# A change to a kernel

A Trainium2 kernel in raw Bass for eight cores. Each change is traced through the code before it is run; then its result is given, and at the end why.

## The inputs

From the reference program:

~~~python
kernel_name = 'mk_sandwich_d1_jaxref_1024_7175d4'
def setup_inputs(seed: int = 0):
    np.random.seed(seed)
    _w = jnp.asarray
    def _L0_attn_setup():
        import jax, jax.numpy as jnp
        import numpy as np
        D_MODEL = 1024
        NUM_HEADS = 16
        SEG = 512
        DIL = 4
        HEAD_DIM = D_MODEL // NUM_HEADS
        key = jax.random.key(seed)
        ks = jax.random.split(key, 5)
        B, S = (4, 4096)
        sc = D_MODEL ** (-0.5)
        def w(k):
            return jax.random.normal(k, (D_MODEL, D_MODEL), jnp.float32) * sc
        z = jnp.zeros((D_MODEL,), jnp.float32)
        return {'x': jax.random.normal(ks[0], (B, S, D_MODEL), jnp.float32), 'Wq': w(ks[1]), 'bq': z, 'Wk': w(ks[2]), 'bk': z, 'Wv': w(ks[3]), 'bv': z, 'Wo': w(ks[4]), 'bo': z}
    _L0_attn_in = _L0_attn_setup()
    def _L0_ffn_setup():
        import jax, jax.numpy as jnp
        import numpy as np
        DIM = 1024
        HIDDEN = 3072
        SCALE = 1.0 / 127.0
        def _dequant(w_int, dtype):
            return w_int.astype(dtype) * jnp.asarray(SCALE, dtype)
        key = jax.random.key(seed)
        k_x, k_g, k_u, k_d = jax.random.split(key, 4)
        x = jax.random.normal(k_x, (4, 2048, DIM), dtype=jnp.float32)
        w_gate = jax.random.randint(k_g, (HIDDEN, DIM), -127, 128, dtype=jnp.int32)
        w_up = jax.random.randint(k_u, (HIDDEN, DIM), -127, 128, dtype=jnp.int32)
        w_down = jax.random.randint(k_d, (DIM, HIDDEN), -127, 128, dtype=jnp.int32)
        return {'x': x, 'w_gate': w_gate, 'w_up': w_up, 'w_down': w_down}
    _L0_ffn_in = _L0_ffn_setup()
    _d = {
        "L0_attn_x": _L0_attn_in["x"],
        "L0_attn_Wq": _L0_attn_in["Wq"],
        "L0_attn_bq": _L0_attn_in["bq"],
        "L0_attn_Wk": _L0_attn_in["Wk"],
        "L0_attn_bk": _L0_attn_in["bk"],
        "L0_attn_Wv": _L0_attn_in["Wv"],
        "L0_attn_bv": _L0_attn_in["bv"],
        "L0_attn_Wo": _L0_attn_in["Wo"],
        "L0_attn_bo": _L0_attn_in["bo"],
        "L0_ffn_w_gate": _L0_ffn_in["w_gate"],
        "L0_ffn_w_up": _L0_ffn_in["w_up"],
        "L0_ffn_w_down": _L0_ffn_in["w_down"],
    }
    _x0 = _d["L0_attn_x"]
    _d["L0_attn_x"] = jax.random.normal(jax.random.fold_in(jax.random.key(seed), 1), (32, 2048, 1024), dtype=_x0.dtype)
    del _x0
    return _d
~~~

## The kernel

This version passes the check below. Parts that the changes do not touch are left out, as marked.

~~~python
import contextlib
import numpy as np
import ml_dtypes
import concourse.bass as bass
import concourse.mybir as mybir
from concourse.bass_utils import run_bass_kernel_spmd
F32 = mybir.dt.float32
BF16 = mybir.dt.bfloat16
I32 = mybir.dt.int32
AF = mybir.ActivationFunctionType
ALU = mybir.AluOpType
AX = mybir.AxisListType
BFNP = ml_dtypes.bfloat16
D = 1024
HID = 3072
KC = 8
HCN = 24
# ... lines 18 to 24 left out
ST = 4
# ... lines 26 to 42 left out
def build_nc(units=UNITS):
# ... lines 44 to 56 left out
    with contextlib.ExitStack() as ctx:
# ... lines 58 to 63 left out
        x0 = E(nc.sbuf_tensor("x0", [128, 4 * D], F32))
# ... lines 65 to 68 left out
        with contextlib.ExitStack() as pctx:
            stage = pctx.enter_context(nc.sbuf_tensor("stage", [128, 2 * D], BF16))
        uw = E(nc.sbuf_tensor("uw", [128, 2 * 512], F32))
# ... lines 72 to 81 left out
        with contextlib.ExitStack() as pctx:
            gux = pctx.enter_context(nc.sbuf_tensor("gux", [128, RING * 2 * D], BF16))
            x1 = pctx.enter_context(nc.sbuf_tensor("x1", [128, 4 * D], F32))
# ... lines 85 to 113 left out
        d_t1 = [sem(f"dt1{j}") for j in range(4)]
        d_t3 = [sem(f"dt3{j}") for j in range(4)]
# ... lines 116 to 119 left out
        t_w = sem("tw")
        t_t = sem("tt")
        t_g = sem("tg")
        t_gu = sem("tgu")
        t_b = sem("tb")
# ... lines 125 to 182 left out
        def sum_no(m, i):
            return 5 * ORDER.index(m) + i
        def staged(n):
            return (gu[:, 8 * D:9 * D], xs[:, 4 * D:5 * D], stage[:, 0:D], stage[:, D:2 * D])[n % 4]
        def sums_stored(n):
            return [(d_ks[b], 16 * len(range(b, n, 4))) for b in range(4) if b < n]
        def turn(a, third, j):
            return 8 * third + 4 * a + j
# ... lines 191 to 193 left out
            return pa[1] if a > ST else pa[1 + ch] if a < 2 else pa[1 - ch]
        def v_bank(a, ch):
            return pa[0] if a > ST else pf[ch] if a < 2 else pa[2 - ch]
        def s_bank(a, ch):
            return pa[2 - ch] if a > ST else pa[3 * ch] if a < 2 else pa[2 + ch]
        def o_bank(a, i):
            return pa[(2 + i) % 3] if a > ST else pa[i % 4]
        def att(i, a, ch):
            t, o = (h, 18 + 2 * i + ch) if a < 2 else (xh, 2 * i + ch)
            return t[:, 512 * o:512 * o + 512]
        def st(c, w=1):
            return stats[:, c:c + w]
        def xrow(u, j):
            return (x1 if u == 1 else x0)[:, D * j:D * j + D]
# ... lines 208 to 220 stand in the diff
        def half(t, i):
            return t[:, 512 * i:512 * i + 512]
        def xT_cols(t, j):
            return t[:].rearrange("p (c s) -> p c s", s=512)[:, :, 128 * j:128 * j + 128]
        def landed(n):
            return sum(1 for m in range(n + 1) if slot(m) == slot(n) and cast(m) == cast(n))
        def stores(n):
            return sum(1 for m in range(n + 1) if slot(m) == slot(n) and keeps(m))
        def block_no(p, m, i):
            return BLOCKS * (GROUPS * (p - ST) + m) + i
        def block_slot(n):
            o = D * (n % SLOTS)
            return gu[:, o:o + D]
        def quarter(n, i):
# ... lines 235 to 237 left out
        def gu_done(p):
            return (t_gu, HCN * (p + 1)) if p < ST else (t_b, block_no(p + 1, 0, 0))
# ... lines 240 to 243 left out
        def xh_slot(j):
            return xh[:, D * j:D * j + D]
# ... lines 246 to 262 left out
        def product_no(p, s, n):
            return 14 * (p - 1) + 7 * s + SUBS[s].index(n) + 1
# ... lines 265 to 276 left out
        def h_sum_no(p, s, b, n):
            before_p = sum(5 * len(batches(u)) + 5 for u in range(1, p))
            return before_p + 5 * (len(batches(p)) if s else b) + H_SUMS[s].index(n) + 1
# ... lines 280 to 283 left out
        def h_extra(n, pairs):
            return hx[:].rearrange("p (n q t) -> p n q t", n=3, t=128)[:, (3, 1, 2).index(n), pairs, :]
# ... lines 286 to 289 left out
        def w_extra(n, pairs):
            return wx[:].rearrange("p (n q d) -> p n q d", n=3, d=512)[:, (1, 6, 7).index(n), pairs, :]
# ... lines 292 to 300 left out
        with nc.Block() as block:
            @block.sync
            def _(eng):
                def load_x(u, j):
                    b, s = rows(u, j)
                    eng.dma_start(out=xrow(u, j), in_=x_d[b, s, :]).then_inc(x_sem(u, j), 16)
# ... lines 307 to 309 left out
                def after_x1(u, j):
                    eng.wait_ge(a_x1, 4 * u + j + 1)
# ... lines 312 to 315 left out
                def load_gu(n):
                    eng.wait_ge(t_gu, before(n) + 1)
# ... lines 318 to 320 left out
                    if m is not None:
                        eng.wait_ge(d_kd[m], 32)
                        eng.wait_ge(v_ks, 5 * ORDER.index(m) + 5)
                    eng.wait_ge(d_st[slot(n % HCN)], 16)
                    eng.dma_start(out=gu_slot(n), in_=scr_gu[n % HCN - 16]).then_inc(d_gu[slot(n)], 16)
                def keep_gu(n):
                    eng.wait_ge(d_gi[slot(n)], 16 * landed(n))
                    eng.dma_start(out=scr_gu[n - 16], in_=gu_slot(n)).then_inc(d_st[slot(n)], 16)
# ... lines 329 to 339 left out
                def load_block(p, m, i):
                    n = block_no(p, m, i)
                    if n >= SLOTS:
                        eng.wait_ge(t_b, n - SLOTS + 1)
                    elif n // 2 < RING:
                        eng.wait_ge(t_gu, HCN * ST - 6 + n // 2 + 1)
                    else:
                        for done in sums_stored(5 * GROUPS):
                            eng.wait_ge(*done)
                    if p == ST:
                        eng.wait_ge(d_st[slot(16 + m)], 16)
                        eng.wait_ge(d_kd[m], 32)
                        for done in sums_stored(sum_no(m, 5)):
                            eng.wait_ge(*done)
                    if i in (3, 7):
                        src = scr_gu[m, :, 0:D] if i == 3 else scr_gu[m, :, D:2 * D]
                    else:
                        src = scr_s[m, {0: 1, 1: 2, 2: 0, 4: 3, 5: 5, 6: 4, 8: 6}[i]]
                    eng.dma_start(out=block_slot(n), in_=src).then_inc(d_b[n % SLOTS], 16)
# ... lines 359 to 379 stand in the diff
                        if ST <= a < units:
                            for i in range(3):
                                load_block(a, *divmod(3 * k + i, BLOCKS))
                        elif a < units:
                            if not cast(HCN * a + k):
                                load_gu(HCN * a + k)
                            for m in PAIRS[a]:
                                if k == 2 * m + 3:
                                    keep_quarters(a, m)
                                if k == 2 * m + 5:
                                    keep_sums(m)
                        if k in (1, 2) and a > ST and a + 1 < units:
                            after_x1(a + 1, k + 1)
                            load_x(a, k + 1)
                        if k == 2 and 2 <= a < units:
                            for j in range(4):
# ... lines 396 to 406 stand in the diff
            def _(eng):
                chain = 0
                def load_proj(r, i):
                    eng.dma_start(out=wqkv[:, 2048 * i:2048 * i + 2048], in_=wqkv_d[r, i]).then_inc(d_q[i], 16)
                def load_wo(r):
                    eng.dma_start(out=wo[:], in_=wo_d[r]).then_inc(d_wo, 16)
                def load_gu(n):
                    if before(n) is not None:
                        eng.wait_ge(t_gu, before(n) + 1)
                        if stores(before(n)):
                            eng.wait_ge(d_st[slot(n)], 16 * stores(before(n)))
                        m = pair_of(before(n))
                        if m is not None:
                            eng.wait_ge(d_kd[m], 32)
                            eng.wait_ge(v_ks, 5 * ORDER.index(m) + 5)
# ... lines 422 to 433 left out
                def l1(a, j, w):
                    eng.wait_ge(v_l1, 4 * a + j + w)
                    if a:
                        eng.wait_ge(a_x1, 4 * (a - 1) + j + w)
                    rstd(MV1 + 2 * j, VE1 + j, R1 + j, w, EPS)
                    eng.tensor_scalar(
                        st(T1 + j, w), stats[:, MV1 + 2 * j:MV1 + 2 * j + 2 * w:2], -1.0, None, ALU.mult).then_inc(g_ch, 1)
                    step()
                    eng.tensor_tensor(st(NM1 + j, w), st(T1 + j, w), st(R1 + j, w), ALU.mult).then_inc(g_l1, w)
# ... lines 443 to 483 left out
                l1(0, 0, 1)
                l1(0, 1, 1)
                eng.wait_ge(d_x[0][3], 16)
                load_proj(0, 0)
                l1(0, 2, 1)
                load_proj(0, 1)
                l1(0, 3, 1)
                load_proj(0, 2)
# ... lines 492 to 494 left out
                if units > 1:
                    l1(1, 0, 2)
                    l1(1, 2, 2)
# ... lines 498 to 511 left out
                    if k in (12, 15, 18, 21):
                        load_wd(8 + k // 3)
                    if k == 19 and units > 1:
                        l2(1, 0, 4)
                for k in range(16, HCN):
                    load_wd(k)
                for p in range(units):
                    a = p + 1
                    more = a < units
                    ints = [k for k in range(HCN) if more and cast(HCN * a + k)]
                    reload = a % 4 == 3 and a + 1 < units
                    if p >= ST and p + 2 < units:
                        l1(p + 2, 0, 2)
                        l1(p + 2, 2, 2)
# ... lines 526 to 532 stand in the diff
                        l2(a, 2, 2)
                        for j in range(4):
                            l3(a, j, 1)
                    if 0 < p < ST and more:
                        l2(a, 0, 4)
# ... lines 538 to 569 stand in the diff
                    i = turn(a, third, j)
                    if third:
                        eng.wait_ge(a_x3, 4 * a + j + 1)
                    else:
                        eng.wait_ge(a_x1, 4 * a + j + 1)
                    if i < 12:
                        if i >= 6:
                            eng.wait_ge(a_cp, i - 5)
                        elif i >= 2:
                            eng.wait_ge(v_cp, i - 1)
                        dst = pt[i % 2]
                    else:
                        eng.wait_ge(v_wo, 16)
                        dst = pt[2 + j]
                    for c in range(KC):
                        ins = eng.transpose(dst[:, 128 * c:128 * c + 128], xh_slot(j)[:, 128 * c:128 * c + 128], ident[:])
                    ins.then_inc(t_t, 1)
# ... lines 587 to 592 left out
                def proj_q(a, ch):
                    if ch == 0:
                        if a == 0:
                            eng.wait_ge(v_cp, 4)
                        elif a == 1:
                            eng.wait_ge(a_cp, 4)
                        else:
                            for j in range(4):
                                eng.wait_ge(d_t1[j], 16 * (a - 1))
# ... lines 602 to 612 left out
                def proj_k(a, ch):
                    if a > ST and ch == 1:
                        eng.wait_ge(v_qk, 2 * a + 1)
                    elif a >= 2 and ch == 1:
# ... lines 617 to 619 left out
                def proj_v(a, ch):
# ... lines 621 to 625 left out
                    elif a >= 2 and ch == 1:
# ... lines 627 to 636 left out
                def out_proj(a, j):
# ... lines 638 to 641 left out
                    for hf in range(2):
# ... lines 643 to 652 left out
                        ins.then_inc(t_w, 1)
                def gate_up(p, k):
# ... lines 655 to 658 left out
                    if k == 0:
                        if p == 0:
                            eng.wait_ge(a_cp, 4 * min(units, 2))
                        elif p == 1:
                            eng.wait_ge(v_cp, 8)
                        else:
                            for j in range(4):
                                eng.wait_ge(d_t3[j], 16 * (p - 1))
# ... lines 667 to 670 left out
                    elif p == 1:
                        eng.wait_ge(v_y, 6 + 2 * k)
                    elif p and k == 0:
                        eng.wait_ge(a_y, y_no(p - 1, 4))
                        eng.wait_ge(v_d, comb_no(p - 1, 1, 3))
                    elif p:
# ... lines 677 to 684 left out
                    ins.then_inc(t_gu, 1)
                def sums_of(p, m, i, bank, rhs):
                    n = block_no(p, m, i)
# ... lines 688 to 696 left out
                    ins.then_inc(t_b, 1)
                def plain_half(p, m, i, bank):
                    n = block_no(p, m, i)
# ... lines 700 to 704 left out
                    ins.then_inc(t_b, 1)
# ... lines 706 to 775 left out
                def product(p, s, n, b, first):
                    pairs = [*range(7), 8, 9, 10, 7, 11] if p >= ST else range(HP)
                    for i, q in enumerate(pairs):
# ... lines 779 to 783 left out
                        ins = eng.matmul(
                            sub_bank(p, s, b)[:], left, right, start=(first and i == 0), stop=(i == HP - 1),
# ... lines 786 to 899 left out
            def _(eng):
# ... lines 901 to 911 left out
                def ln1(a, j):
                    eng.wait_ge(x_sem(a, j), 16 * x_here(a))
                    if a:
                        eng.wait_ge(g_l1, 4 * (a - 1) + j + 1)
                    row_stats(xrow(a, j), MV1 + 2 * j, v_l1)
                def turn_evict(a, third, j):
                    i = turn(a, third, j)
                    eng.wait_ge(t_t, i + 1)
                    if third:
                        eng.wait_ge(t_gu, HCN * a)
# ... lines 922 to 949 left out
                def wo_half(a, i):
# ... lines 951 to 954 left out
                    eng.wait_ge(t_w, 8 * a + i + 1)
# ... lines 956 to 976 left out
                def h_mul(p, k):
                    n = HCN * p + k
                    eng.wait_ge(a_si, n + 1)
                    eng.wait_ge(t_gu, n + 1)
                    if p:
                        eng.wait_ge(*h_free(p))
                    eng.tensor_mul(half(h, k), half(silu, k % 2), pf[2 * (k % 2) + 1][:]).then_inc(v_h, 1)
                def quarter_sum(a, m, i):
                    n0 = HCN * a + 2 * m
                    a11, a12, a21, a22 = [quarter(n0 + c, hf) for c in range(2) for hf in range(2)]
                    x0, x1, op = [
                        (a11, a22, ALU.add), (a21, a22, ALU.add), (a11, a12, ALU.add),
                        (a21, a11, ALU.subtract), (a22, a12, ALU.subtract)][i]
                    for n in (n0, n0 + 1):
                        eng.wait_ge(d_gi[slot(n)], 16 * landed(n))
# ... lines 992 to 997 stand in the diff
                    t = xT3[:].rearrange("p (c s) -> p c s", s=512)
                    b11, b12, b21, b22 = [t[:, c:c + 4, o:o + 256] for c in (0, 4) for o in (0, 256)]
                    for j in range(4):
                        eng.wait_ge(d_t3[j], 16 * (a - 1))
                    if a == ST:
                        for done in sums_stored(5 * GROUPS):
                            eng.wait_ge(*done)
                    for i, (x0, x1, op) in enumerate([
                            (b11, b22, ALU.add), (b12, b22, ALU.subtract), (b21, b11, ALU.subtract),
                            (b11, b12, ALU.add), (b21, b22, ALU.add)]):
                        eng.tensor_tensor(
                            xs_sum(i).rearrange("p (c s) -> p c s", s=256), x0, x1, op).then_inc(v_xs, 1)
                def u_of(p, m):
                    eng.wait_ge(t_b, block_no(p, m, 2) + 1)
# ... lines 1012 to 1017 left out
                def c22_of(p, m):
                    eng.wait_ge(t_b, block_no(p, m, 6) + 1)
# ... lines 1020 to 1024 left out
                def c11_of(p, m):
                    eng.wait_ge(t_b, block_no(p, m, 8) + 1)
# ... lines 1027 to 1034 left out
                    eng.tensor_mul(half(h, 2 * m + 1)[:, 0:256], silu[:, 768:1024], pR[:, 256:512]).then_inc(v_h, 1)
                def mul_plain(p, m):
                    eng.wait_ge(a_si, h_done(p, m, 1))
                    eng.wait_ge(t_b, block_no(p, m, 7) + 1)
                    eng.tensor_mul(half(h, 16 + m), silu[:, 0:512], pf[1][:]).then_inc(v_h, 1)
                def mul22(p, m):
                    eng.wait_ge(a_si, h_done(p, m, 4))
                    eng.tensor_mul(half(h, 2 * m + 1)[:, 256:512], silu[:, 512:768], uw[:, 256:512]).then_inc(v_h, 1)
                def mul11(p, m):
                    eng.wait_ge(a_si, h_done(p, m, 5))
                    eng.tensor_mul(half(h, 2 * m)[:, 0:256], silu[:, 768:1024], uw[:, 768:1024]).then_inc(v_h, 1)
                def groups(p):
                    a = p + 1
                    more = a < units
# ... lines 1049 to 1056 stand in the diff
                        if more:
                            if m == 1:
                                sub_max(a, 0)
                            if m == 2:
                                sub_max(a, 1)
                                attn(a, 0)
                            if m == 3:
                                attn(a, 1)
                            if m == 4:
                                for i in (2, 3):
                                    wo_half(a, i)
                            if m == 5:
                                wo_half(a, 6)
                                wo_half(a, 7)
# ... lines 1071 to 1111 left out
                def ln4_apply(j):
                    eng.wait_ge(g_l4, j + 1)
                    eng.tensor_scalar(
                        y_row(0, j), y_row(0, j), st(R4 + j), st(B4 + j), ALU.mult, ALU.add).then_inc(v_t, 1)
                def w_sum(n, q):
                    pairs = slice(q, q + 2)
                    x0, x1, op = {
# ... lines 1119 to 1121 left out
                    eng.tensor_tensor(dst, w_part(x0, pairs), w_part(x1, pairs), op).then_inc(v_ws, 1)
                def h_sum(s, n, pairs):
                    x0, x1, op = {
# ... lines 1125 to 1127 left out
                    eng.tensor_tensor(dst, h_part(x0, s, pairs), h_part(x1, s, pairs), op).then_inc(v_e, 1)
# ... lines 1129 to 1158 left out
                def comb_c11(p, s):
# ... lines 1160 to 1163 left out
                    if s == 0:
                        x0, x1, op = half(uw, 1), sub_bank(p, s, "Q")[:], ALU.subtract
                    else:
                        x0, x1, op = sub_bank(p, s, "X")[:], half(uw, 0), ALU.add
                    eng.tensor_tensor(y_row(p, s)[:, 0:512], x0, x1, op).then_inc(v_d, 1)
                def comb_c22(p, s):
                    eng.wait_ge(t_m, product_no(p, s, 6))
                    eng.wait_ge(*y_free(p, s + 2))
                    if s == 0:
                        x0, x1, op = sub_bank(p, s, "X")[:], half(uw, 0), ALU.add
                    else:
                        x0, x1, op = half(uw, 1), sub_bank(p, s, "Q")[:], ALU.subtract
                    eng.tensor_tensor(y_row(p, s + 2)[:, 512:1024], x0, x1, op).then_inc(v_d, 1)
                def downs(p):
                    a = p + 1
                    rest = a < units and p >= ST
                    first_sums(p, len(batches(p)) - 1)
                    if rest:
                        x2(a, 0)
                        ln3(a, 0)
                        x2(a, 1)
                    comb_u(p, 0)
                    if rest:
                        ln3(a, 1)
                        x2(a, 2)
                    comb_w(p, 0)
                    if rest:
# ... lines 1191 to 1214 stand in the diff
                    comb_c22(p, 1)
                    ln4(p, 3)
                eng.memset(st(HALF, 4), -0.5).then_inc(v_one, 1)
                for j in range(4):
                    ln1(0, j)
                for j in range(4):
                    turn_evict(0, 0, j)
                    if units > 1:
                        ln1(1, j)
                eng.wait_ge(d_c, 32)
                qk_mul(0, 0)
                qk_mul(0, 1)
                sub_max(0, 0)
                sub_max(0, 1)
# ... lines 1229 to 1248 left out
                for p in range(units):
# ... lines 1250 to 1256 left out
                    for k in range(HCN):
                        h_mul(p, k)
                        for m in PAIRS.get(p, ()):
                            late = k - max(0, 2 * m - 1)
                            if 0 <= late < 3:
                                for i in range(2 * late, min(5, 2 * late + 2)):
                                    quarter_sum(p, m, i)
                        if k == 1 and p == 1:
                            ln4_apply(3)
                        if k == 0 and p == 1:
                            ln4(0, 3)
                            for i in range(4):
                                eng.wait_ge(d_st[RING + i], 16)
                                eng.wait_ge(d_s[i], 32)
                            eng.wait_ge(a_x3, 8)
                        if p == 1:
                            for i in (2 * k, 2 * k + 1) if 2 * k < len(W_SUMS) * HP // 2 else ():
# ... lines 1274 to 1281 stand in the diff
                            qk_mul(a, 0)
                        if p and k == 4:
                            qk_mul(a, 1)
                        k += early
                        if k == 5:
                            sub_max(a, 0)
                            sub_max(a, 1)
                        if k == 7:
                            attn(a, 0)
                        if k == 8:
                            attn(a, 1)
                        if 10 <= k < 14:
                            wo_evict(a, k - 10)
                        if 11 <= k < 15:
# ... lines 1296 to 1298 left out
                        if k == 17:
                            x2(a, 1)
                        if k == 18:
                            ln3(a, 0)
                        if k == 19:
                            x2(a, 2)
                        if k == 20:
                            ln3(a, 1)
                        if k == 21:
                            x2(a, 3)
                        if k == 22:
                            ln3(a, 2)
                        if k == 23:
                            ln3(a, 3)
# ... lines 1313 to 1321 stand in the diff
                    y_evict(2)
                    y_evict(3)
                    ln4(0, 1)
                    if more:
                        for j in range(4):
                            turn_evict(1, 1, j)
                    ln4_apply(0)
                    ln4_apply(1)
                    y_evict(4)
                    y_evict(5)
                    ln4(0, 2)
                    y_evict(6)
                    y_evict(7)
                    ln4_apply(2)
                    if not more:
                        ln4(0, 3)
                        ln4_apply(3)
            @block.scalar
            def _(eng):
                def x1_apply(a, j):
# ... lines 1342 to 1359 stand in the diff
                    eng.wait_ge(g_l3, 4 * a + j + 1)
                    if a == 0:
                        eng.wait_ge(t_t, turn(min(units - 1, 1), 0, j) + 1)
                    if a == 1:
# ... lines 1364 to 1370 stand in the diff
                def turn_evict(a, third, j):
                    i = turn(a, third, j)
                    eng.wait_ge(t_t, i + 1)
                    if not third:
                        eng.wait_ge(t_v, 2 * a)
                    eng.activation(
                        xT_cols(xT3 if third else xT1, j), pt[i % 2][:].rearrange("p (c s) -> p c s", s=128),
                        AF.Copy).then_inc(a_cp, 1)
                def x1_turn(a, j):
                    eng.wait_ge(a_x1, 4 * a + j + 1)
                    eng.wait_ge(t_v, 2 * a)
                    eng.dma_start_transpose(out=xT_cols(xT1, j), in_=x1_slot(a, j)).then_inc(d_t1[j], 16)
                def x3_turn(a, j):
                    eng.wait_ge(a_x3, 4 * a + j + 1)
                    eng.wait_ge(*gu_done(a - 1))
                    eng.dma_start_transpose(out=xT_cols(xT3, j), in_=xh_slot(j)).then_inc(d_t3[j], 16)
# ... lines 1387 to 1392 left out
                def v_evict(a, ch):
                    eng.wait_ge(t_v, 2 * a + ch + 1)
                    if a:
                        eng.wait_ge(t_w, 8 * a)
# ... lines 1397 to 1409 left out
                def m2_copy(p, m):
                    g = GROUPS * (p - ST) + m
                    eng.wait_ge(t_b, block_no(p, m, 1) + 1)
# ... lines 1413 to 1420 left out
                def silu_part(p, m, i):
                    g = GROUPS * (p - ST) + m
                    at = block_no(p, m, 0) + 1
                    if i == 1:
                        dst, src = silu[:, 0:512], pf[0][:]
                        eng.wait_ge(t_b, at + 3)
                        eng.wait_ge(v_h, h_done(p, m - 1, 3) if g else h_done(ST - 1))
                    if i == 2:
                        dst, src = silu[:, 512:768], pQ[:, 0:256]
                        eng.wait_ge(t_b, at + 4)
                        eng.wait_ge(v_h, h_done(p, m - 1, 4) if g else h_done(ST - 1))
                    if i == 3:
                        dst, src = silu[:, 768:1024], pR[:, 0:256]
                        eng.wait_ge(t_b, at + 5)
# ... lines 1435 to 1444 left out
                def x1(a, j):
                    if a < units:
                        x1_apply(a, j)
                        x1_turn(a, j)
                def groups(p):
                    a = p + 1
                    more = a < units
                    nxt = p + 2 < units
                    for m in range(GROUPS):
                        m2_copy(p, m)
                        if more and m == 2:
                            exps(a, 0)
                        if more and m == 3:
                            exps(a, 1)
                        if m == 0:
                            ln4_apply(p - 1, 1)
                        silu_part(p, m, 1)
                        if m == 0:
                            ln4_apply(p - 1, 3)
                        if more and m == 1:
                            q_evict(a, 1)
                        silu_part(p, m, 2)
                        silu_part(p, m, 3)
                        if more and m == 0:
# ... lines 1469 to 1475 stand in the diff
                            v_evict(a, 0)
                        if nxt and 2 <= m < 6:
                            x1_apply(p + 2, m - 2)
                        silu_part(p, m, 5)
                def r_copy(p, s):
                    eng.wait_ge(t_m, product_no(p, s, 2 if s == 0 else 5))
                    if s:
                        eng.wait_ge(v_d, comb_no(p, 0, 5))
                    elif p >= ST:
                        eng.wait_ge(v_h, h_done(p, GROUPS - 1, 4))
                    else:
                        for done in sums_stored(5 * len([m for u in PAIRS if u <= p for m in PAIRS[u]])):
                            eng.wait_ge(*done)
                    if s == 0 and 1 < p < ST:
                        eng.wait_ge(v_d, comb_no(p - 1, 1, 5))
                    eng.activation(half(uw, 0), sub_bank(p, s, "R")[:], AF.Copy).then_inc(a_dc, 1)
                def c12_evict(p, s):
                    eng.wait_ge(t_m, product_no(p, s, 5 if s == 0 else 3))
                    if s:
                        eng.wait_ge(v_d, comb_no(p, 1, 3))
                    if p + 1 < units:
                        eng.wait_ge(v_x2, 4 * (p + 1) + 4)
                    if s == 0:
                        eng.wait_ge(*y_free(p, s))
                    eng.activation(
                        y_row(p, s)[:, 512:1024], sub_bank(p, s, "Q" if s == 0 else "R")[:], AF.Copy).then_inc(a_y, 1)
                def c21_evict(p, s):
                    eng.wait_ge(t_m, product_no(p, s, 4 if s == 0 else 2))
                    if s == 0:
                        eng.wait_ge(v_d, comb_no(p, 0, 3))
                    eng.wait_ge(*y_free(p, s + 2))
                    eng.activation(
                        y_row(p, s + 2)[:, 0:512], sub_bank(p, s, "R" if s == 0 else "Q")[:], AF.Copy).then_inc(a_y, 1)
                def ln4_apply(p, j):
                    eng.wait_ge(g_l4, 4 * p + place(p, j) + 1)
                    eng.activation(
                        y_row(p, j), y_row(p, j), AF.Identity, bias=st(B4 + j), scale=st(R4 + j)).then_inc(a_t, 1)
                def x3(a, j):
                    if a < units:
                        x3_apply(a, j)
# ... lines 1516 to 1538 stand in the diff
                eng.dma_start(out=blk[:], in_=c_blk[:, :]).then_inc(d_c, 16)
                eng.dma_start(out=bqkv[:], in_=bqkv_d[:, :]).then_inc(d_c, 16)
                eng.wait_ge(v_one, 1)
                eng.activation(st(T4, 4), st(HALF, 4), AF.Exp)
                for j in range(4):
                    x1_apply(0, j)
                eng.dma_start(out=bo[:], in_=bo_d.broadcast_to([128, D])).then_inc(d_bo, 16)
                eng.wait_ge(d_c, 32)
                q_evict(0, 0)
                q_evict(0, 1)
                if units > 1:
                    x1_apply(1, 0)
                    x1_apply(1, 1)
                v_evict(0, 0)
# ... lines 1553 to 1562 left out
                x3_apply(0, 0)
                if units > 1:
                    v_evict(1, 0)
                x3_apply(0, 1)
# ... lines 1567 to 1570 left out
                x3_apply(0, 2)
                turn_evict(0, 1, 2)
                x3_apply(0, 3)
                turn_evict(0, 1, 3)
                for p in range(units):
                    a = p + 1
                    more = a < units
                    nxt = a + 1 < units
                    if p >= ST:
                        groups(p)
                        downs(p)
                        continue
                    for k in range(HCN):
                        silu_g(p, k)
                        if k == 0 and p > 1:
# ... lines 1586 to 1593 stand in the diff
                            v_evict(a, 0)
                            q_evict(a, 1)
                        if more and p and k == 4:
                            v_evict(a, 1)
                        if more and k == (6 if p else 2):
                            exps(a, 0)
                            exps(a, 1)
                    if p:
                        downs(p)
                        continue
                    if more:
                        for j in range(4):
                            x3_apply(a, j)
                    for j in range(4):
                        x1(a + 1, j)
                if units > 1:
                    ln4_apply(units - 1, 1)
                    ln4_apply(units - 1, 3)
# ... lines 1612 to 1651 left out
~~~

## The check

Each version is built for the chip and then run in the instruction-level simulator with its race detector on. The run must end, and the outputs must be finite and agree with the reference within bounds. A version can fail by a data race, a semaphore race, a deadlock, NaN or inf, wrong values, a read of memory that it has not written, or a refusal by the build. The simulator fills memory that was never written with NaN and refuses most reads of bytes that still belong to an earlier tile. The race detector takes semaphore waits and drains, with what follows from them, as order. Queue order serves between TensorE's matmuls and transposes, except in the row-tile case below; on another engine it does not order a compute instruction's write after an earlier compute instruction's read, whatever the distance. It also counts as data races, when nothing orders them, two engines on one PSUM bank and 32-partition quadrant, reads included; two matmuls from different row tiles of one tiling mode into one bank and quadrant; and two Pool instructions in which different Q7 cores both read or both write the same 16 partitions, the cores being counted from each operand's start partition. A wait on an engine's compute instruction covers its earlier compute instructions. Most reads of SBUF or PSUM bytes last written under another tensor's name are refused, padding included.

## Change 1, to the kernel above

~~~diff
--- before.py
+++ after.py
@@ -208,13 +208,15 @@
         def x_here(u, again=False):
             if u == 1:
                 return 1
-            if again and u >= 2:
-                return 2 * u if u + 1 < units else 2 * u - 1
-            return {0: 1, 2: 2}.get(u, 2 * u - 3)
+            if again and u > ST:
+                return 2 * u - 3 if u + 1 < units else 2 * u - 4
+            return {0: 1}.get(u, max(u, 2 * u - 6))
         def x_sem(u, j):
             return d_x[int(u == 1)][j]
         def x1_slot(u, j):
-            return xh_slot((3, 0, 2, 3)[j] if u > 2 else j)
+            if u == 2 and j < 2:
+                return stage[:, D * j:D * j + D]
+            return xh_slot((3, 0, 2, 3)[j] if u > ST + 1 else j)
         def rows(u, j):
             r, b = divmod(u, 4)
             return b, slice(512 * j + r, 512 * j + 512, 4)
@@ -359,21 +361,16 @@
                 for u in range(min(units, 2)):
                     for j in range(4):
                         load_x(u, j)
-                eng.wait_ge(t_gu, 18)
+                eng.wait_ge(t_gu, 12)
                 for j in range(4):
                     store_x2(0, j)
-                for k in range(16, 20):
-                    keep_gu(k)
                 for j in range(4 if units > 2 else 0):
                     after_x2(0, j)
                     load_x(2, j)
-                for k in range(20, HCN):
+                for k in range(16, HCN):
                     keep_gu(k)
                 for j in range(4 if units > 1 else 0):
                     store_x2(1, j)
-                for j in range(4 if units > 3 else 0):
-                    after_x1(2, j)
-                    load_x(3, j)
                 for p in range(units):
                     a = p + 1
                     for k in range(HCN):
@@ -396,11 +393,13 @@
                                 store_x2(a, j)
                             for j in range(4 if a + 1 < units else 0):
                                 after_x2(a, j)
-                                load_x(min(a + 2, units - 1), j)
-                        again = (12, 16) if a >= ST else (17, 18, 19, 20)
-                        if k in again and a and a + 2 < units:
-                            after_x1(a + 2, again.index(k))
-                            load_x(a + 1, again.index(k))
+                                load_x(a + 1 if a <= ST else min(a + 2, units - 1), j)
+                            for j in range(4 if a == ST else 0):
+                                after_x1(a + 1, j)
+                                load_x(a + 2, j)
+                        if k in (12, 16) and ST <= a and a + 2 < units:
+                            after_x1(a + 2, k // 4 - 3)
+                            load_x(a + 1, k // 4 - 3)
                 for i in range(4):
                     eng.wait_ge(d_f[i], 16 * units)
             @block.gpsimd
@@ -526,7 +525,7 @@
                     if p >= ST and reload:
                         eng.wait_ge(t_v, 2 * a + 2)
                         load_proj((a + 1) // 4, 0)
-                        eng.wait_ge(t_b, block_no(p, 4, 0) + 1)
+                        eng.wait_ge(t_b, block_no(p, 5, 0) + 1)
                         load_proj((a + 1) // 4, 1)
                     if p >= ST and more:
                         l2(a, 0, 2)
@@ -538,32 +537,38 @@
                     if p == 0 and more:
                         for j in range(4):
                             l3(a, j, 1)
+                        if p + 2 < units:
+                            l1(p + 2, 0, 2)
+                            l1(p + 2, 2, 2)
                     for k in range(6):
                         if k in ints:
                             load_gu(HCN * a + k)
                         if 0 < p < ST and more and k in (0, 2, 4, 5):
                             l3(a, (0, 2, 4, 5).index(k), 1)
-                    if p == 0 and p + 2 < units:
-                        l1(p + 2, 0, 2)
-                        l1(p + 2, 2, 2)
+                    first = 0 < p < ST and p + 2 < units
+                    if first:
+                        l1(p + 2, 0, 1)
+                        l1(p + 2, 1, 1)
+                    if reload:
+                        eng.wait_ge(t_w, 8 * a + 8)
+                        eng.wait_ge(d_t3[3], 16 * (a - 1))
+                        if p < ST:
+                            load_proj((a + 1) // 4, 0)
+                            load_proj((a + 1) // 4, 1)
                     for j in range(4) if p == 0 else (0, 2, 1, 3):
                         l4(p, j)
+                        if first and j == 2:
+                            l1(p + 2, 3, 1)
                         fin(p, j)
+                        if first and j == 0:
+                            l1(p + 2, 2, 1)
                         if reload and j == 0:
-                            eng.wait_ge(t_w, 8 * a + 8)
-                            eng.wait_ge(d_t3[3], 16 * (a - 1))
-                            if p < ST:
-                                load_proj((a + 1) // 4, 0)
-                                load_proj((a + 1) // 4, 1)
+                            load_proj((a + 1) // 4, 2)
                         if reload and j == 2:
-                            load_proj((a + 1) // 4, 2)
-                        if reload and j == 1:
                             load_wo((a + 1) // 4)
                     for k in ints:
                         if k >= 6:
                             load_gu(HCN * a + k)
-                        if k == 11 and a + 2 < units:
-                            l1(a + 2, 0, 4)
             @block.tensor
             def _(eng):
                 def pe_turn(a, third, j):
@@ -992,6 +997,8 @@
                     n = sum_no(m, i)
                     if n >= 4:
                         eng.wait_ge(d_ks[n % 4], 16 * (n // 4))
+                    elif n >= 2:
+                        eng.wait_ge(d_t1[n - 2], 16)
                     eng.tensor_tensor(
                         staged(n).rearrange("p (w c) -> p w c", c=512), x0, x1, op).then_inc(v_ks, 1)
                 def xs_sums(a):
@@ -1049,8 +1056,11 @@
                     for m in range(GROUPS):
                         u_of(p, m)
                         w_of(p, m)
-                        if p + 2 < units:
-                            if m < 2:
+                        if p + 2 < units and m < 2:
+                            if p == ST:
+                                ln1(p + 2, 2 * m)
+                                ln1(p + 2, 2 * m + 1)
+                            else:
                                 ln1(p + 2, m + 2)
                         if m >= 4:
                             first_sums(p, m - 4)
@@ -1191,24 +1201,34 @@
                         ln3(a, 2)
                         x2(a, 3)
                         ln3(a, 3)
+                    first = p < ST and p + 2 < units
+                    if first:
+                        ln1(p + 2, 0)
                     comb_wr(p, 0)
+                    if first:
+                        ln1(p + 2, 1)
                     second_sum(p, 1)
                     comb_c11(p, 0)
                     ln4(p, 0)
                     second_sum(p, 3)
                     second_sum(p, 12)
+                    if first:
+                        ln1(p + 2, 2)
                     comb_c22(p, 0)
                     ln4(p, 2)
                     second_sum(p, 2)
                     second_sum(p, 21)
+                    if first:
+                        ln1(p + 2, 3)
                     comb_u(p, 1)
                     comb_w(p, 1)
                     if ST <= a < units:
                         xs_sums(a)
-                    if p + 3 < units:
+                    later = p >= ST and p + 3 < units
+                    if later:
                         ln1(p + 3, 0)
                     comb_wr(p, 1)
-                    if p + 3 < units:
+                    if later:
                         ln1(p + 3, 1)
                     comb_c11(p, 1)
                     ln4(p, 1)
@@ -1274,8 +1294,8 @@
                                 w_sum(W_SUMS[i % len(W_SUMS)], 2 * (i // len(W_SUMS)))
                         if p and k in (7, 15, 21):
                             first_sums(p, k // 8)
-                        if p and (3 if p == 1 else 5) <= k < 7 and p + 2 < units:
-                            ln1(p + 2, k - 3)
+                        if p == 0 and k >= 20 and units > 2:
+                            ln1(2, k - 20)
                         if not more:
                             continue
                         if p and k == 2:
@@ -1313,9 +1333,6 @@
                     if p:
                         downs(p)
                         continue
-                    if a + 1 < units:
-                        for j in range(4):
-                            ln1(a + 1, j)
                     y_evict(0)
                     y_evict(1)
                     ln4(0, 0)
@@ -1342,18 +1359,19 @@
                     eng.wait_ge(g_l1, 4 * a + j + 1)
                     if a == 1:
                         eng.wait_ge(t_t, turn(0, 0, j) + 1)
-                    if a == 2:
+                    if a == 2 and j >= 2:
                         eng.wait_ge(t_t, turn(1, 1, j) + 1)
-                    if a > 2 and j == 1:
+                    if 2 < a <= ST + 1:
+                        eng.wait_ge(d_t3[j], 16 * (a - 2))
+                    if a > ST + 1 and j == 0:
+                        eng.wait_ge(d_t3[3], 16 * (a - 3))
+                        eng.wait_ge(d_t1[3], 16 * (a - 2))
+                    if a > ST + 1 and j == 1:
                         eng.wait_ge(t_s, 2 * a)
-                    if a > 2 and j == 2:
+                    if a > ST + 1 and j == 2:
                         eng.wait_ge(v_a, 2 * a)
-                    if a > 2 and j == 3:
+                    if a > ST + 1 and j == 3:
                         eng.wait_ge(d_t1[0], 16 * (a - 1))
-                    if a == 3 and j == 0:
-                        eng.wait_ge(t_t, turn(1, 1, 3) + 1)
-                    if a > 3 and j == 0:
-                        eng.wait_ge(d_t3[3], 16 * (a - 3))
                     eng.activation(
                         x1_slot(a, j), xrow(a, j), AF.Identity, bias=st(NM1 + j), scale=st(R1 + j)).then_inc(a_x1, 1)
                 def x3_apply(a, j):
@@ -1364,7 +1382,7 @@
                         eng.wait_ge(t_t, turn(0, 1, j) + 1)
                     if a >= 2:
                         eng.wait_ge(d_t1[j], 16 * (a - 1))
-                    if j != 1 and 2 <= a < units - 1:
+                    if j != 1 and ST < a < units - 1:
                         eng.wait_ge(d_t1[j or 1], 16 * a)
                     eng.activation(
                         xh_slot(j), xrow(a, j), AF.Identity, bias=st(NM3 + j), scale=st(R3 + j)).then_inc(a_x3, 1)
@@ -1469,7 +1487,7 @@
                             q_evict(a, 0)
                         if more and m == 2:
                             v_evict(a, 1)
-                        if nxt and 3 <= m < 7:
+                        if nxt and 3 <= m < 5:
                             x1_turn(p + 2, m - 3)
                         silu_part(p, m, 4)
                         if more and m == 1:
@@ -1516,23 +1534,35 @@
                         x3_turn(a, j)
                 def downs(p):
                     a = p + 1
-                    more = a < units
                     if p < ST:
+                        x3_turn(a, 0)
+                        x3_turn(a, 1)
+                        x3(a, 2)
+                        r_copy(p, 0)
+                        x3(a, 3)
+                        c12_evict(p, 0)
+                        c21_evict(p, 0)
+                        x1(a + 1, 0)
+                        x1(a + 1, 1)
+                        r_copy(p, 1)
+                        x1(a + 1, 2)
+                        ln4_apply(p, 0)
+                        ln4_apply(p, 2)
+                        x1(a + 1, 3)
+                    else:
+                        if a + 1 < units:
+                            x1_turn(a + 1, 2)
+                            x1_turn(a + 1, 3)
+                        r_copy(p, 0)
+                        c12_evict(p, 0)
                         x3(a, 0)
-                    r_copy(p, 0)
-                    if more:
-                        x3_apply(a, int(p < ST))
-                    c12_evict(p, 0)
-                    if more:
-                        x3_turn(a, int(p < ST))
-                    if p >= ST:
                         x3(a, 1)
-                    c21_evict(p, 0)
-                    x3(a, 2)
-                    x3(a, 3)
-                    r_copy(p, 1)
-                    ln4_apply(p, 0)
-                    ln4_apply(p, 2)
+                        c21_evict(p, 0)
+                        x3(a, 2)
+                        x3(a, 3)
+                        r_copy(p, 1)
+                        ln4_apply(p, 0)
+                        ln4_apply(p, 2)
                     c21_evict(p, 1)
                     c12_evict(p, 1)
                 eng.dma_start(out=ident[:], in_=c_ident[:, :]).then_inc(d_id, 16)
@@ -1586,8 +1616,8 @@
                             ln4_apply(p - 1, 1)
                         if k == 1 and p > 1:
                             ln4_apply(p - 1, 3)
-                        if p and k in (8, 10, 12, 14):
-                            x1(p + 2, (k - 8) // 2)
+                        if more and p and k in (21, 23):
+                            x3_apply(a, k // 2 - 10)
                         if more and p and k == 2:
                             q_evict(a, 0)
                         if more and p and k == 3:
~~~

### Trace

**1. Hunks in order.**
- `x_here`, `x1_slot`: new load counts for `d_x[0]`. Unit 2 rows 0 and 1 go to `stage`; the permuted `xh` slots start at unit 6.
- Sync: `t_gu` wait 18 to 12, the `keep_gu` loops merged after the unit 2 loads, the early load of unit 3 removed, and the later x loads rearranged.
- Gpsimd: `load_proj` wait moved to block group 5. `l1(2)` goes before the `load_gu` calls. For 0<p<ST, `l1(p+2, …)` is split around `l4`/`fin`. Reload waits move up, and the `k == 11` `l1` is removed.
- Vector: `quarter_sum` n=2,3 waits on `d_t1`; `ln1` moves into `downs`, `groups` and p=0 k>=20.
- Scalar: `x1_apply` and `x3_apply` waits, `x1_turn` split, `downs` reordered, `x3_apply` at k=21 and 23, and `x1` at k=8..14 removed.

**2. Do the `d_x[0][j]` counts agree with the loads?** Taking 16 units (four batches, four residues), the loads go u0=1, u2=2, then at a=2 u3=3 and at a=3 u4=4. At a=4 there are u5=5 and u6=6. The reload of u5 is 7, at k=12,16 for j=0,1 and at a=5 k=1,2 for j=2,3. Then u7=8, u6 again=9, u8=10. The formula `max(u, 2*u - 6)` gives 2,3,4,5,6,8,10, and `2*u - 3` gives 7 and 9. At the end, u15 first is 24 (a=13), u14 again 25, and u15 again 26 = 2·15−4. All agree. For u=2..4 the row is not reloaded, so the first count serves.

**3. Can `stage` be overwritten under the transpose of unit 2?** `stage` is 4096 bytes in a scope closed before `uw`, also 4096 bytes, so they may share bytes. `x1_apply(2,0)` writes `stage` at the end of p=0 on ACT, and `x1_turn(2,0)` reads it under the same name and raises `d_t1[0]` to 16. The sum n=2 then waits `d_t1[n - 2], 16`, and n=3 waits `d_t1[1]`. `uw` is first written by `r_copy(1,0)` after `sums_stored(...)`, which includes n=2 and n=3 if pair group 1 gives at least four sums. The new wait closes it on those printed lines.

**4. Does `xh` lose an ordering for slots 0 and 1?** `x1_apply(2,0)` no longer waits for `t_t`. The next ACT write to slot 0 is `q_evict(2,0)` at p=1 k=2, behind `x1_apply(2,2)`, which waited `turn(1,1,2)+1` = 15. A wait on a PE instruction covers its earlier ones, so the reads of `turn(1,1,0)` and `turn(1,1,1)` are covered.
For a=3..5, `x1_apply` waits `d_t3[j], 16*(a-2)`, which is the transpose of x3 of unit a−1 out of the same `xh_slot(j)`. Closed.

**5. Does p=0 still progress?** Sync loads unit 2 after t_gu 12 and `after_x2(0,j)`. Vector runs `ln1(2, k-20)` at k=20..23; it waits `g_l1` 5..8, which `l1(1, …)` supplies early. Gpsimd then runs `l1(2,0,2)` and `l1(2,2,2)`, and ACT runs `x1(2,j)` after `x3_apply(1,j)`. No queue waits on a later item of itself here.

**6. ACT at p=1, k=21 and 23.** `x3_apply(2,0)` needs `g_l3` = 9. Vector does `ln3(a,0)` at k=18, before any `h_mul` that needs the later silu. Gate/up banks alternate by k%2, so with silu 21 done the PE can reach k=23. The gpsimd `load_gu` calls ahead of `l3` look only at older chunks, though the ring size is left out. No cycle appears.

**7. `downs(p)` for 0<p<ST, four queues, p=1 (a=2, next unit 3).**
Vector: `ln1(3,0)`, `comb_wr`, `ln1(3,1)`, …, `ln4(1,0)`, …, `ln1(3,2)`, `comb_c22`, `ln4(1,2)`, …, `ln1(3,3)`.
Gpsimd: `l1(3,0,1)`, `l1(3,1,1)`, then j=0: `l4(1,0)`, `fin(1,0)`, and only then `l1(p + 2, 2, 1)`. Then j=2: `l4(1,2)`, `l1(3,3,1)`, `fin(1,2)`.
ACT: `x1(3,0)`, `x1(3,1)`, `r_copy(1,1)`, `x1(3,2)`, `ln4_apply(1,0)`, `ln4_apply(1,2)`, `x1(3,3)`.

**8. Can `x1(3,2)` ever start?** `x1_apply(3,2)` waits `g_l1, 4 * a + j + 1` = 4·3+2+1 = 15. The `l1` calls add `w`: unit 2 leaves g_l1 at 12, `l1(3,0,1)` gives 13 and `l1(3,1,1)` gives 14. The 15th comes only from `l1(3,2,1)`, behind `fin(1,0)` in the gpsimd queue.

**9. What does `fin(1,0)` need?** Its body is left out. It handles row 0's final result: sync ends by waiting `d_f[i]` at 16·units, and `l4` before it only yields `R4`/`B4` through `g_l4`. The normalised row is made in place by `ln4_apply(1,0)` on ACT, `y_row(p, j), y_row(p, j)` with `.then_inc(a_t, 1)`. A correct `fin(1,0)` must therefore wait for that `a_t`. The Trainium skill's DMA page says that DMA engines do not wait on semaphores and that the wait sits on the issuing sequencer, so a wait for a DMA here would hold the gpsimd queue and `l1(3,2,1)` behind it.

**10. The circle.** ACT sits at `x1(3,2)` waiting for g_l1=15. That increment stands behind `fin(1,0)` on gpsimd. `fin(1,0)` waits for `ln4_apply(1,0)`, which stands behind `x1(3,2)` on ACT. No other queue prints an increment of `g_l1` or an `ln4_apply(1,0)`. In the old order `l1(a+2)` came at k==11 after the `fin` calls and `x1` ran at k=8..14 of the next iteration, after `ln4_apply`, so there was no such circle. For j=3 the new `l1(p+2,3,1)` precedes `fin(p,2)`, and `x1(·,3)` follows `ln4_apply(p,2)`, so that one is harmless.

**11. Remaining places.** At ST, `x1_turn` for m=3,4 covers j=0,1 and `downs` covers j=2,3. `x1_apply(6+,0)` waits `d_t3[3]` and `d_t1[3]`. The gpsimd reload waits on `t_w` and `d_t3[3]` come before `l4` and need attention and transposes. In sync, `after_x1(5,j)` at a=4 would inherit the same circle at p=3.

**12. Weighing.** The counts, `stage` and `xh` come out ordered. The circle of step 10 is met on every schedule at p=1, provided that `fin` waits for the applied row, which its role demands though its body is not printed. The forecast is a hang at p=1.

Verdict before the run: it deadlocks (chance of passing: 14 in 100).

### Result

The version deadlocked.

~~~text
DeadlockException: Deadlock detected!
simulate(): machine quiescent with 5 timeline(s) still parked — deadlock:
  Core 0: ACT waits for PL, PL waits for ACT.
  Core 0: ACT is stuck at I-27875 (EventSemaphore, just before kernel.py:1375): s_gl1 (Sem234) is 14 and must be >= 15. PL I-3272 (TensorTensor, kernel.py:441) would add 1, but comes 11 instructions after I-3261, where PL is stuck; 29 more instructions would add to it.
  Core 0: PL is stuck at I-3261 (EventSemaphore, just before kernel.py:481): s_at (Sem231) is 0 and must be >= 1. ACT I-27882 (Activation, kernel.py:1529) would add 1, but comes 7 instructions after I-27875, where ACT is stuck; 59 more instructions would add to it.
  Core 0: SP is stuck at I-183 (EventSemaphore, just before kernel.py:341): s_vks (Sem208) is 10 and must be >= 11. DVE I-21306 (TensorTensor, kernel.py:1002) would add 1, but comes 28 instructions after I-21278, where DVE is stuck; 29 more instructions would add to it.
  Core 0: DVE is stuck at I-21278 (EventSemaphore, just before kernel.py:913): s_ay (Sem227) is 2 and must be >= 4. ACT I-27893 (Activation, kernel.py:1525) would add 1, but comes 18 instructions after I-27875, where ACT is stuck; 57 more instructions would add to it.
  Core 0: PE is stuck at I-7159 (EventSemaphore, just before kernel.py:789): s_ay (Sem227) is 2 and must be >= 3. ACT I-27893 (Activation, kernel.py:1525) would add 1, but comes 18 instructions after I-27875, where ACT is stuck; 57 more instructions would add to it.
~~~

## Trying a fix

Step 10 found this circle. ACT's `s_gl1` 14 below 15 is `x1(3,2)`; PL's `s_at` 0 below 1 is `fin(1,0)`. SP, DVE and PE follow. `l1(p + 2, 2, 1)` must precede `fin(p, 0)`, as row 3's already precedes `fin(p, 2)`; ACT's order then stays.

~~~diff
--- before.py
+++ after.py
@@ -558,9 +558,7 @@
                     for j in range(4) if p == 0 else (0, 2, 1, 3):
                         l4(p, j)
-                        if first and j == 2:
-                            l1(p + 2, 3, 1)
+                        if first and j in (0, 2):
+                            l1(p + 2, 2 + j // 2, 1)
                         fin(p, j)
-                        if first and j == 0:
-                            l1(p + 2, 2, 1)
                         if reload and j == 0:
                             load_proj((a + 1) // 4, 2)
~~~

`l1(3,2,1)` now waits only for `ln1(3,2)`, which DVE had already passed when it parked at `ln4(1,1)`. It supplies count 15, ACT reaches `ln4_apply(1,0)`, and `fin(1,0)` follows. The `g_l1` order and totals stay. The risk is a second fault behind the first: units 4 to 6 change slots and load counts, and several waits there are left out. The printed waits agree, so passing is more likely than not. Chance of passing: 75 in 100.

The patched version passed the check.

The run confirms the repair for the checked program; the patched version was not run on a chip. The patch cures the fault: row 2's `l1` merely moves ahead of `fin(p, 0)`, as row 3's already stands ahead of `fin(p, 2)`, so `fin(p, 0)` gives up its earlier place. "waits only" is false: `l1` also waits `a_x1` 11, given by `x1(2,2)`. Unit 6 keeps its slots; units 2 to 5 change theirs. DVE's place at `ln4(1,1)` is inferred from the `a_y` count of 4, since the body of `ln4` is left out.

## Why change 1 failed

Each queue here issues in program order, so a wait holds everything behind it; the rule comes from the code and the message. Before the change, `l1(a + 2, …)` came at `k == 11`, ahead of the next iteration's `fin` calls, and ACT's `x1(a + 2, …)` ran at k=8..14 of that next iteration, so no apply that `fin` needs stood behind a wait for a later `l1`.

A chip would hang too (not run): the Trainium skill's PSUM page calls the ScalarE and GpSimdE queues strict FIFO.

The trace in hindsight. The forecast was right. Steps 8 to 10 hold and decided it.

Step 9 inferred the wait inside the left-out `fin`, and the message confirmed it. Step 6 left the ring size open, and the run got past that point. Step 11 expected the same circle at p=3; the failing run stopped before it, and the patched version passes there.

To carry over. When a change moves an instruction that waits ahead of other work on its queue, or moves the producer of the count it waits for, find that producer and check that it does not stand, directly or through other queues, behind a wait for the work now placed later.
